# A change to a kernel

A Trainium2 kernel in Tile for eight cores. Each change is traced through the code before it is run; then its result is given, and at the end why.

## The inputs

From the reference program:

~~~python
kernel_name = 'mk_adaln_d1_jaxref_r4_26d60f'
~~~

The reference program's inputs, by name, type and shape, before any split over the cores:

~~~text
L0_attn_X: bfloat16 [2, 1024, 512]
L0_attn_W_in: bfloat16 [512, 1536]
L0_attn_b_in: bfloat16 [1536]
L0_attn_W_out: bfloat16 [512, 512]
L0_attn_b_out: bfloat16 [512]
L0_attn_gamma: bfloat16 [512]
L0_attn_beta: bfloat16 [512]
L0_ffn_gate_w: bfloat16 [512, 8]
L0_ffn_w_gate: bfloat16 [8, 512, 352]
L0_ffn_w_up: bfloat16 [8, 512, 352]
L0_ffn_w_down: bfloat16 [8, 352, 512]
L0_ffn_sw_gate: bfloat16 [512, 704]
L0_ffn_sw_up: bfloat16 [512, 704]
L0_ffn_sw_down: bfloat16 [704, 512]
L0_c: bfloat16 [2, 512]
L0_wmod: bfloat16 [512, 3072]
~~~

## The kernel

This version passes the check below.

~~~python
import numpy as np
import ml_dtypes
import concourse.bass as bass
from concourse import mybir
AF = mybir.ActivationFunctionType
ALU = mybir.AluOpType
F32 = mybir.dt.float32
BF = mybir.dt.bfloat16
U32 = mybir.dt.uint32
GROUPS = [list(range(8))]
def input_shard_spec():
    return {
        "L0_attn_X": ("core_a", ("core_b", "hbm"), None),
        "L0_c": ("core_a", None),
    }
def _core_table():
    tab = np.zeros((8, 128, 544), np.float32)
    inv = 1.0 / 10000.0 ** (np.arange(0, 256, 2, dtype=np.float32) / np.float32(256))
    for r in range(8):
        for t in range(2):
            pos = (r % 4) * 256 + t * 128 + np.arange(128, dtype=np.float32)
            ang = (pos[:, None] * inv[None, :]).astype(np.float32)
            tab[r, :, t * 128 : (t + 1) * 128] = np.cos(ang)
            tab[r, :, 256 + t * 128 : 256 + (t + 1) * 128] = np.sin(ang)
        b = r // 4
        tab[r, :, 512 + 16 * b : 512 + 16 * b + 16] = 1.0
    return tab.astype(ml_dtypes.bfloat16)
def _shared_table():
    tab = np.zeros((128, 512), np.float32)
    tab[:, 0:128] = np.eye(128)
    tab[:, 128:256] = np.triu(np.ones((128, 128)), 1)
    tab[:, 256:384] = 1.0
    tab[:, 384:512] = np.arange(128)[None, :]
    return tab.astype(ml_dtypes.bfloat16)
def kernel(tc, ins, outs):
    nc = tc.nc
    X, Win, b_in = ins["L0_attn_X"], ins["L0_attn_W_in"], ins["L0_attn_b_in"]
    Wout, b_out = ins["L0_attn_W_out"], ins["L0_attn_b_out"]
    gamma, beta = ins["L0_attn_gamma"], ins["L0_attn_beta"]
    c_in, wmod = ins["L0_c"], ins["L0_wmod"]
    out = outs[0]
    core_tab = nc.inline_tensor(_core_table(), name="core_tab")
    sh_tab = nc.inline_tensor(_shared_table(), name="sh_tab")
    def sync_after(later, earlier):
        tc.add_manual_dep(
            later.ins, earlier.ins.name,
            mybir.DependencyInfo(mybir.DependencyClass.Sync, mybir.DependencyReason.DATA),
            reason="loads behind the exchange",
        )
    with (
        tc.sbuf_pool(name="w", bufs=1) as wp,
        tc.psum_pool(name="ps", bufs=4) as pp,
        tc.psum_pool(name="kv", bufs=4) as kvp,
    ):
        def bank(dt=F32):
            return pp.tile([128, 512 if dt == F32 else 1024], dt, tag="ps", name="ps")
        def kbank():
            return kvp.tile([128, 512], F32, tag="kv", name="kv")
        engs = {mybir.EngineType.PE, mybir.EngineType.Activation, mybir.EngineType.DVE, mybir.EngineType.Pool, mybir.EngineType.SP}
        with tc.sbuf_pool(name="a", bufs=1) as ap, tc.sbuf_pool(name="r", bufs=2) as rp, tc.manual_schedule(engines=engs):
            x = ap.tile([128, 2, 512], BF, name="x")
            xv = X[0].rearrange("(t p) d -> p t d", p=128)
            cT = ap.tile([128, 4], BF, name="cT")
            nc.scalar.dma_start(out=cT[:], in_=c_in[0, :].rearrange("(p j) -> p j", j=4))
            for t in range(2):
                nc.sync.dma_start(out=x[:, t, :], in_=xv[:, t, :])
            sht = wp.tile([128, 512], BF, name="sht")
            nc.scalar.dma_start(out=sht[:], in_=sh_tab[:, :])
            wms = [ap.tile([128, 4, n], BF, name=f"wm{i}") for i, n in enumerate((1024, 512, 1024, 512))]
            wmo = (0, 1024, 1536, 2560)
            def wmcol(i):
                g = (0, 0, 1, 2, 2, 3)[i]
                return wms[g], i * 512 - wmo[g]
            wmv = wmod[:, :].rearrange("(p j) n -> p j n", j=4)
            for j in range(2):
                nc.sync.dma_start(out=wms[0][:, 2 * j : 2 * j + 2, :], in_=wmv[:, 2 * j : 2 * j + 2, 0:1024])
            winq = ap.tile([128, 4, 512], BF, name="winq")
            win = [ap.tile([128, 1024], BF, name=f"win{k}") for k in range(4)]
            winv = Win[:, :].rearrange("(k p) n -> p k n", p=128)
            nc.sync.dma_start(out=win[0][:], in_=winv[:, 0, 512:1536])
            nc.sync.dma_start(out=wms[1][:], in_=wmv[:, :, 1024:1536])
            for k in range(1, 4):
                nc.sync.dma_start(out=win[k][:], in_=winv[:, k, 512:1536])
            pid = nc.sync.partition_id()
            tab = ap.tile([128, 544], BF, name="tab")
            nc.sync.dma_start(out=tab[:], in_=core_tab[bass.ds(pid, 1), :, :].rearrange("o p n -> p (o n)"))
            nc.sync.dma_start(out=winq[:], in_=winv[:, :, 0:512])
            wout = ap.tile([128, 4, 512], BF, name="wout")
            nc.sync.dma_start(out=wout[:, 0:2, :], in_=Wout[0:256, :].rearrange("(p k) n -> p k n", k=2))
            nc.sync.dma_start(out=wout[:, 2:4, :], in_=Wout[256:512, :].rearrange("(k p) n -> p k n", p=128))
            nc.sync.dma_start(out=wms[2][:], in_=wmv[:, :, 1536:2560])
            late = []
            swg = wp.tile([128, 4, 1408], BF, name="swg")
            nc.sync.dma_start(out=swg[:, :, 0:704], in_=ins["L0_ffn_sw_gate"][:, :].rearrange("(k p) n -> p k n", p=128))
            heat = ap.tile([128, 512], BF, name="heat")
            nc.vector.memset(heat[:], 0.0)
            warm = ap.tile([1, 2], F32, name="warm")
            nc.vector.memset(warm[:], 0.0)
            nc.scalar.activation(warm[:, 1:2], warm[:, 0:1], AF.Silu)
            nhalf = ap.tile([128, 2], F32, name="nhalf")
            nc.vector.memset(nhalf[:], -0.5)
            gbt = ap.tile([128, 4, 33], BF, name="gbt")
            nc.vector.memset(gbt[:], 0.0)
            inv512 = ap.tile([128, 1], BF, name="inv512")
            nc.vector.memset(inv512[:], 1.0 / 512)
            ms = ap.tile([128, 2, 33], BF, name="ms")
            nc.vector.memset(ms[:], 0.0)
            one4 = ap.tile([1, 132], BF, name="one4")
            nc.vector.memset(one4[:], 1.0)
            hot33 = ap.tile([1, 33], BF, name="hot33")
            nc.vector.memset(hot33[:], 0.0)
            nc.vector.memset(hot33[:, 32:33], 1.0)
            ef = ap.tile([128, 8], F32, name="ef")
            nc.vector.memset(ef[:], float(np.e))
            def heater(n):
                hot = bank()
                for _ in range(n):
                    nc.tensor.matmul(hot[:], heat[:, 0:128], heat[:], start=True, stop=True)
            heater(10)
            gbr = ap.tile([8, 128], BF, name="gbr")
            nc.gpsimd.dma_start(out=gbr[0:4, :], in_=gamma[:].rearrange("(k p) -> k p", p=128))
            nc.gpsimd.dma_start(out=gbr[4:8, :], in_=beta[:].rearrange("(k p) -> k p", p=128))
            brow = ap.tile([1, 1536], BF, name="brow")
            nc.gpsimd.dma_start(out=brow[:], in_=b_in[:].rearrange("(o n) -> o n", o=1))
            bor = ap.tile([1, 512], BF, name="bor")
            nc.gpsimd.dma_start(out=bor[:], in_=b_out[:].rearrange("(o n) -> o n", o=1))
            gw = ap.tile([128, 4, 8], BF, name="gw")
            nc.gpsimd.dma_start(out=gw[:], in_=ins["L0_ffn_gate_w"][:, :].rearrange("(k p) e -> p k e", p=128))
            cos = tab[:, 0:256].rearrange("p (t n) -> p t n", t=2)
            sin = tab[:, 256:512].rearrange("p (t n) -> p t n", t=2)
            amask = tab[:, 512:544].rearrange("p (s c) -> p s c", s=8)
            idb = sht[:, 0:128]
            onesb = sht[:, 256:384]
            cs = ap.tile([128, 4], BF, name="cs")
            nc.scalar.activation(cs[:], cT[:], AF.Silu)
            csr = ap.tile([128, 4, 128], BF, name="csr")
            nc.scalar.copy(csr[:], cs[:].rearrange("p (j o) -> p j o", o=1).broadcast_to([128, 4, 128]))
            def bcast(ps, i, js):
                w, o = wmcol(i)
                for j in js:
                    nc.tensor.matmul(ps[:], csr[:, j, :], w[:, j, o : o + 512], start=j == 0, stop=j == 3)
                return ps
            def cols(ps, off, i, js, first, last):
                w, o = wmcol(i)
                for j in js:
                    for q in range(4):
                        nc.tensor.matmul(ps[:, off + q : off + q + 1], w[:, j, o + q * 128 : o + q * 128 + 128], cs[:, j : j + 1], start=first and j == 0 and q == 0, stop=last and j == 3 and q == 3)
            def plus_one(ps, off):
                nc.tensor.matmul(ps[:, off : off + 4], one4[:, 0:128], one4[:, 128:132], start=False, stop=False)
            def rstd(mv, name):
                v = ap.tile([128, 2], F32, name=name + "v")
                r = ap.tile([128, 2], F32, name=name + "r")
                nc.vector.tensor_scalar(v[:], mv[:, :, 1], 1e-5, None, op0=ALU.add)
                nc.gpsimd.tensor_tensor(r[:], v[:], nhalf[:], op=ALU.pow)
                return r
            def stats(src, name):
                mv = ap.tile([128, 2, 2], F32, name=name + "mv")
                st = rp.tile([128, 2, 6], F32, name="st")
                for t in range(2):
                    nc.vector.bn_stats(st[:, t, :], src[:, t, :])
                for t in range(2):
                    nc.vector.bn_aggr(mv[:, t, :], st[:, t, :])
                return mv, rstd(mv, name)
            mv1, r1 = stats(x, "s1")
            pgb = bank(BF)
            nc.tensor.transpose(pgb[:, 0:8], gbr[:], idb[0:8, 0:8])
            pcol = bank()
            cols(pcol, 4, 1, (0, 1), True, False)
            cols(pcol, 0, 0, (0, 1), False, False)
            plus_one(pcol, 4)
            pca, psa = kbank(), kbank()
            bcast(pca, 1, (0, 1))
            bcast(psa, 0, (0, 1))
            g32 = ap.tile([128, 8], F32, name="g32")
            nc.vector.tensor_copy(g32[:], pgb[:, 0:8])
            nc.gpsimd.tensor_scalar(gbt[:, :, 0], g32[:, 0:4], -1.0, None, op0=ALU.mult)
            nc.gpsimd.tensor_copy(gbt[:, :, 32], g32[:, 4:8])
            z = ap.tile([128, 2, 512], BF, name="z", tag="t2a")
            for t in range(2):
                nc.vector.tensor_scalar(z[:, t, :], x[:, t, :], mv1[:, t, 0:1], r1[:, t : t + 1], op0=ALU.subtract, op1=ALU.mult)
            pz = []
            for kk in range(2):
                p = bank(BF)
                for t in range(2):
                    for k2 in range(2):
                        k = kk * 2 + k2
                        nc.tensor.transpose(p[:, k2 * 256 + t * 128 : k2 * 256 + t * 128 + 128], z[:, t, k * 128 : k * 128 + 128], idb)
                pz.append(p)
            cols(pcol, 4, 1, (2, 3), False, False)
            cols(pcol, 0, 0, (2, 3), False, True)
            mc = ap.tile([128, 4, 4], F32, name="mc")
            pc2 = pcol[:, 0:8].rearrange("p (a k) -> p a k", a=2)
            nc.vector.tensor_tensor(mc[:, 2:4, :], pc2, g32[:, 0:4].rearrange("p (o k) -> p o k", o=1).broadcast_to([128, 2, 4]), op=ALU.mult)
            nc.vector.tensor_copy(mc[:, 0:2, :], pc2)
            bcast(pca, 1, (2, 3))
            bcast(psa, 0, (2,))
            nc.tensor.matmul(psa[:], one4[:, 0:128], bor[:], start=False, stop=False)
            bcast(psa, 0, (3,))
            hg = ap.tile([128, 4, 256], BF, name="hg", tag="t2d")
            hT = ap.tile([128, 4, 256], BF, name="hT", tag="t2c")
            ca1 = ap.tile([128, 512], F32, name="ca1")
            sab = ap.tile([128, 512], F32, name="sab")
            def hmake(dst, a, b, k):
                src = pz[k // 2][:, (k % 2) * 256 : (k % 2) * 256 + 256]
                if k < 2:
                    nc.scalar.activation(dst[:, k, :], src, AF.Identity, bias=mc[:, b, k : k + 1], scale=mc[:, a, k : k + 1])
                else:
                    nc.vector.tensor_scalar(dst[:, k, :], src, mc[:, a, k : k + 1], mc[:, b, k : k + 1], op0=ALU.mult, op1=ALU.add)
            for k in range(4):
                hmake(hg, 3, 2, k)
            for k in range(4):
                hmake(hT, 1, 0, k)
            nc.scalar.activation(ca1[:], pca[:], AF.Identity, bias=1.0)
            hsq = ap.tile([128, 4, 256], BF, name="hsq", tag="t2b")
            for k in (1, 0):
                nc.vector.tensor_tensor(hsq[:, 2 * k : 2 * k + 2, :], hT[:, 2 * k : 2 * k + 2, :], hT[:, 2 * k : 2 * k + 2, :], op=ALU.mult)
            nc.vector.tensor_copy(sab[:], psa[:])
            hb = ap.tile([128, 2, 512], F32, name="hb", tag="t4a")
            def hbmake(t):
                nc.gpsimd.tensor_scalar(hb[:, t, :], x[:, t, :], mv1[:, t, 0:1], r1[:, t : t + 1], op0=ALU.subtract, op1=ALU.mult)
                nc.gpsimd.tensor_tensor(hb[:, t, :], hb[:, t, :], ca1[:], op=ALU.mult)
                nc.gpsimd.tensor_tensor(hb[:, t, :], hb[:, t, :], sab[:], op=ALU.add)
            hbmake(0)
            kv = [[kbank() for _ in range(2)] for _ in range(2)]
            sb = [bank(), bank()]
            for i in range(2):
                nc.tensor.matmul(sb[i][0:33, :], hot33[:], brow[:, 512 + i * 512 : 1024 + i * 512], start=True, stop=False)
            def split(ap2, i):
                return (
                    ap2[:, 512 * i : 512 * i + 256].rearrange("p (n e) -> p e n", e=2),
                    ap2[:, 512 * i + 256 : 512 * i + 512],
                )
            def sbrow(i, k):
                nc.tensor.matmul(sb[i][0:33, :], gbt[:, k, :], win[k][:, i * 512 : i * 512 + 512], start=False, stop=k == 3)
            def kvmm(k):
                for t in range(2):
                    for i in range(2):
                        for h, rhs in enumerate(split(win[k][:], i)):
                            nc.tensor.matmul(kv[t][i][:, h * 256 : h * 256 + 256], hg[:, k, t * 128 : t * 128 + 128], rhs, start=k == 0 and h == 0, stop=False)
            sbrow(0, 0)
            sbrow(1, 0)
            kvmm(0)
            pga = bank()
            cols(pga, 0, 2, (0, 1, 2, 3), True, True)
            gcol = ap.tile([128, 3, 4], F32, name="gcol")
            nc.vector.tensor_scalar(gcol[:, 0, :], pga[:, 0:4], 0.0, -0.5, op0=ALU.is_ge, op1=ALU.add)
            nc.scalar.activation(gcol[:, 1, :], pga[:, 0:4], AF.Abs, scale=2.0)
            nc.vector.scalar_tensor_tensor(gcol[:, 2, :], gcol[:, 1, :], 0.5, gcol[:, 0, :], op0=ALU.max, op1=ALU.mult)
            ghl = ap.tile([128, 2, 4], BF, name="ghl")
            nc.vector.tensor_copy(ghl[:, 0, :], gcol[:, 2, :])
            nc.vector.tensor_tensor(ghl[:, 1, :], gcol[:, 2, :], ghl[:, 0, :], op=ALU.subtract)
            gd = ap.tile([128, 2, 4, 128], BF, name="gd")
            for a in range(2):
                nc.vector.tensor_tensor(
                    gd[:, a, :, :],
                    ghl[:, a, :].rearrange("p (k o) -> p k o", o=1).broadcast_to([128, 4, 128]),
                    idb.rearrange("p (o n) -> p o n", o=1).broadcast_to([128, 4, 128]),
                    op=ALU.mult,
                )
            sbrow(0, 1)
            sbrow(1, 1)
            kvmm(1)
            psS = bank()
            for t in range(2):
                for m, src in ((0, hT), (1, hsq)):
                    for k2 in range(4):
                        nc.tensor.matmul(psS[:, 2 * m + t : 2 * m + t + 1], src[:, k2, t * 128 : t * 128 + 128], inv512[:], start=k2 == 0, stop=k2 == 3)
            pgr = bank()
            for a in range(2):
                nc.tensor.matmul(pgr[:], onesb, gd[:, a, :, :].rearrange("p k n -> p (k n)"), start=a == 0, stop=a == 1)
            s4 = ap.tile([128, 2, 2], F32, name="s4")
            nc.vector.tensor_copy(s4[:], psS[:, 0:4].rearrange("p (m t) -> p m t", m=2))
            msq = ap.tile([128, 2], F32, name="msq")
            nc.vector.tensor_tensor(msq[:], s4[:, 0, :], s4[:, 0, :], op=ALU.mult)
            var = ap.tile([128, 2], F32, name="var")
            nc.vector.scalar_tensor_tensor(var[:], s4[:, 1, :], 1e-5, msq[:], op0=ALU.add, op1=ALU.subtract)
            r2 = ap.tile([128, 2], F32, name="r2")
            nc.gpsimd.tensor_tensor(r2[:], var[:], nhalf[:], op=ALU.pow)
            nc.vector.tensor_copy(ms[:, :, 0], s4[:, 0, :])
            ga = ap.tile([128, 512], F32, name="ga")
            nc.scalar.copy(ga[:], pgr[:])
            gah = ap.tile([128, 512], BF, name="gah")
            nc.scalar.copy(gah[:], pgr[:])
            sbrow(0, 2)
            sbrow(1, 2)
            kvmm(2)
            sbrow(0, 3)
            sbrow(1, 3)
            kvmm(3)
            nc.vector.tensor_tensor(ms[:, :, 32], var[:], r2[:], op=ALU.mult)
            base = ap.tile([128, 2, 512], F32, name="base")
            def basemake(t):
                nc.vector.tensor_tensor(base[:, t, :], hb[:, t, :], ga[:], op=ALU.mult)
                nc.vector.tensor_tensor(base[:, t, :], base[:, t, :], x[:, t, :], op=ALU.add)
            basemake(0)
            hbmake(1)
            psM = bank()
            for t in range(2):
                nc.tensor.matmul(psM[0:33, t * 128 : t * 128 + 128], ms[:, t, :], idb, start=True, stop=True)
            sbr = ap.tile([33, 1536], BF, name="sbr")
            nc.scalar.copy(sbr[:, 512:1024], sb[0][0:33, :])
            mrows = ap.tile([33, 256], BF, name="mrows")
            nc.scalar.copy(mrows[:], psM[0:33, 0:256])
            nc.vector.tensor_copy(sbr[:, 1024:1536], sb[1][0:33, :])
            for t in range(2):
                for i in (1, 0):
                    for h, rhs in enumerate(split(sbr[:, :], 1 + i)):
                        nc.tensor.matmul(kv[t][i][:, h * 256 : h * 256 + 256], mrows[:, t * 128 : t * 128 + 128], rhs, start=False, stop=h == 1)
            sbq = bank()
            nc.tensor.matmul(sbq[0:33, :], hot33[:], brow[:, 0:512], start=True, stop=False)
            for k in range(4):
                nc.tensor.matmul(sbq[0:33, :], gbt[:, k, :], winq[:, k, :], start=False, stop=k == 3)
            qT = ap.tile([128, 4, 256], BF, name="qT")
            qsl = [slice(0, 256, 2), slice(1, 256, 2), slice(256, 384), slice(384, 512)]
            pqs = [bank(), bank()]
            for c in range(4):
                for k in range(4):
                    nc.tensor.matmul(pqs[c // 2][:, (c % 2) * 256 : (c % 2) * 256 + 256], winq[:, k, qsl[c]], hg[:, k, :], start=k == 0 and c % 2 == 0, stop=False)
            nrm = ap.tile([128, 2, 2], F32, name="nrm")
            Ps, P1s, ws = [], [], []
            for t in range(2):
                ks = ap.tile([128, 2, 512], BF, name=f"ks{t}")
                nc.scalar.copy(ks[:, 1, :], kv[t][1][:])
                nc.vector.tensor_copy(ks[:, 0, :], kv[t][0][:])
                for i in (1, 0):
                    junk = rp.tile([128, 512], BF, name="junk")
                    nc.scalar.activation(junk[:], ks[:, i, :], AF.Square, scale=2.0 if i == 0 else 1.0, accum_out=nrm[:, t, i : i + 1])
                U = rp.tile([128, 2, 128], BF, name="U")
                W = rp.tile([128, 2, 128], BF, name="W")
                P = ap.tile([128, 512], BF, name=f"P{t}")
                P1 = ap.tile([128, 128], BF, name=f"P1{t}")
                cb2 = cos[:, t : t + 1, :].broadcast_to([128, 2, 128])
                sb2 = sin[:, t : t + 1, :].broadcast_to([128, 2, 128])
                nc.vector.tensor_tensor(U[:], ks[:, :, 0:128], cb2, op=ALU.mult)
                nc.vector.tensor_tensor(W[:], ks[:, :, 128:256], sb2, op=ALU.mult)
                nc.vector.tensor_tensor(P[:], ks[:, 0, :], ks[:, 1, :], op=ALU.mult)
                nc.vector.tensor_tensor(U[:], U[:], W[:], op=ALU.subtract)
                nc.vector.tensor_tensor(P1[:], U[:, 0, :], U[:, 1, :], op=ALU.mult)
                pr = rp.tile([128, 1], F32, name="pr")
                nc.gpsimd.tensor_tensor(pr[:], nrm[:, t, 0:1], nrm[:, t, 1:2], op=ALU.mult)
                w = ap.tile([128, 2], BF, name=f"w{t}")
                nc.gpsimd.tensor_tensor(w[:, 0:1], pr[:], nhalf[:, 0:1], op=ALU.pow)
                nc.gpsimd.tensor_scalar(w[:, 1:2], w[:, 0:1], -1.0, None, op0=ALU.mult)
                Ps.append(P)
                P1s.append(P1)
                ws.append(w)
            nc.scalar.copy(sbr[:, 0:512], sbq[0:33, :])
            psA = bank()
            for c in range(4):
                terms = []
                for t in range(2):
                    P, P1, w = Ps[t], P1s[t], ws[t]
                    if c == 0:
                        terms += [(P1[:], w[:, 0:1])]
                    elif c == 1:
                        terms += [(P[:, 0:128], w[:, 0:1]), (P[:, 128:256], w[:, 0:1]), (P1[:], w[:, 1:2])]
                    else:
                        terms += [(P[:, c * 128 : c * 128 + 128], w[:, 0:1])]
                for i, (l, r) in enumerate(terms):
                    nc.tensor.matmul(psA[:, c : c + 1], l, r, start=i == 0, stop=i == len(terms) - 1)
            for c in range(4):
                nc.tensor.matmul(pqs[c // 2][:, (c % 2) * 256 : (c % 2) * 256 + 256], sbr[:, qsl[c]], mrows[:], start=False, stop=c % 2 == 1)
            amine = ap.tile([128, 4], F32, name="amine")
            woutg = ap.tile([128, 4, 512], BF, name="woutg")
            def woutmake(c):
                nc.vector.tensor_tensor(woutg[:, c, :], wout[:, c, :], gah[:], op=ALU.mult)
            basemake(1)
            woutmake(0)
            acopy = nc.vector.tensor_scalar(amine[:], psA[:, 0:4], 0.125, None, op0=ALU.add)
            aall = ap.tile([128, 8, 4], F32, name="aall")
            with tc.collective(replica_groups=GROUPS, shared_outs=[aall[:]], sems=1) as cc:
                (recv,) = cc.sems
                inc = cc.remote_dma_broadcast_einops(aall[:], amine[:], remote_sem=recv, repeat="R p f -> S p R f")
                cc.wait_inc(recv, inc, acquire=[aall[:]])
            for i in range(2):
                nc.scalar.copy(qT[:, i * 2 : i * 2 + 2, :], pqs[i][:].rearrange("p (a n) -> p a n", a=2))
            late.append(nc.sync.dma_start(out=swg[:, :, 704:1408], in_=ins["L0_ffn_sw_up"][:, :].rearrange("(k p) n -> p k n", p=128)))
            sync_after(late[0], acopy)
            swd = wp.tile([128, 6, 512], BF, name="swd")
            nc.gpsimd.memset(swd[0:64, 5, :], 0.0)
            nc.sync.dma_start(out=swd[:, 0:5, :], in_=ins["L0_ffn_sw_down"][0:640, :].rearrange("(k p) n -> p k n", p=128))
            nc.sync.dma_start(out=swd[64:128, 5, :], in_=ins["L0_ffn_sw_down"][640:704, :])
            wgu, wdn = [], []
            for e in range(8):
                g = wp.tile([128, 4, 704], BF, name=f"wgu{e}")
                d = wp.tile([128, 3, 512], BF, name=f"wdn{e}")
                nc.gpsimd.memset(d[0:32, 2, :], 0.0)
                nc.sync.dma_start(out=g[:, :, 0:352], in_=ins["L0_ffn_w_gate"][e].rearrange("(k p) n -> p k n", p=128))
                nc.sync.dma_start(out=g[:, :, 352:704], in_=ins["L0_ffn_w_up"][e].rearrange("(k p) n -> p k n", p=128))
                nc.sync.dma_start(out=d[:, 0:2, :], in_=ins["L0_ffn_w_down"][e, 0:256, :].rearrange("(k p) n -> p k n", p=128))
                nc.sync.dma_start(out=d[32:128, 2, :], in_=ins["L0_ffn_w_down"][e, 256:352, :])
                wgu.append(g)
                wdn.append(d)
                if e == 0:
                    nc.sync.dma_start(out=wms[3][:], in_=wmv[:, :, 2560:3072])
            pcol2 = bank()
            cols(pcol2, 4, 4, (0, 1, 2, 3), True, False)
            plus_one(pcol2, 4)
            cols(pcol2, 0, 3, (0, 1, 2, 3), False, True)
            mc2 = ap.tile([128, 2, 4], F32, name="mc2")
            nc.scalar.copy(mc2[:], pcol2[:, 0:8].rearrange("p (a k) -> p a k", a=2))
            gw32 = ap.tile([128, 4, 8], F32, name="gw32")
            nc.gpsimd.tensor_tensor(gw32[:], gw[:], mc2[:, 1, :].rearrange("p (k o) -> p k o", o=1).broadcast_to([128, 4, 8]), op=ALU.mult)
            gwhl = ap.tile([128, 4, 16], BF, name="gwhl")
            nc.gpsimd.tensor_copy(gwhl[:, :, 0:8], gw32[:])
            nc.gpsimd.tensor_tensor(gwhl[:, :, 8:16], gw32[:], gwhl[:, :, 0:8], op=ALU.subtract)
            sbb = ap.tile([128, 4, 128], BF, name="sbb")
            nc.gpsimd.tensor_copy(sbb[:], mc2[:, 0, :].rearrange("p (k o) -> p k o", o=1).broadcast_to([128, 4, 128]))
            heater(6)
            for c in range(1, 4):
                woutmake(c)
            am = ap.tile([128, 8, 4], F32, name="am")
            nc.vector.tensor_tensor(am[:], aall[:], amask, op=ALU.mult)
            A = ap.tile([128, 4], F32, name="A")
            nc.vector.tensor_reduce(A[:], am[:].rearrange("p s c -> p c s"), axis=mybir.AxisListType.X, op=ALU.add)
            qa = ap.tile([128, 4, 256], BF, name="qa")
            for c in range(4):
                if c == 2:
                    nc.scalar.activation(qa[:, c, :], qT[:, c, :], AF.Copy, scale=A[:, c : c + 1])
                else:
                    nc.vector.tensor_scalar(qa[:, c, :], qT[:, c, :], A[:, c : c + 1], None, op0=ALU.mult)
            x2 = wp.tile([128, 2, 512], F32, name="x2")
            mv3 = ap.tile([128, 2, 2], F32, name="mv3")
            st3 = ap.tile([128, 2, 6], F32, name="st3")
            pys = []
            for t in range(2):
                py = bank()
                for c in range(4):
                    nc.tensor.matmul(py[:], qa[:, c, t * 128 : t * 128 + 128], woutg[:, c, :], start=c == 0, stop=c == 3)
                pys.append(py)
            for t in range(2):
                nc.vector.scalar_tensor_tensor(x2[:, t, :], pys[t][:], r2[:, t : t + 1], base[:, t, :], op0=ALU.mult, op1=ALU.add)
                nc.vector.bn_stats(st3[:, t, :], x2[:, t, :])
            for t in range(2):
                nc.vector.bn_aggr(mv3[:, t, :], st3[:, t, :])
            heater(12)
            r3 = rstd(mv3, "s3")
            nmr = ap.tile([128, 2], F32, name="nmr")
            nc.vector.scalar_tensor_tensor(nmr[:], mv3[:, :, 0], -1.0, r3[:], op0=ALU.mult, op1=ALU.mult)
            z32 = ap.tile([128, 2, 512], F32, name="z32", tag="t4a")
            zh = ap.tile([128, 2, 512], BF, name="zh", tag="t2a")
            zl = ap.tile([128, 2, 512], BF, name="zl", tag="t2b")
            for t in range(2):
                nc.vector.tensor_scalar(zh[:, t, :], x2[:, t, :], mv3[:, t, 0:1], r3[:, t : t + 1], op0=ALU.subtract, op1=ALU.mult)
                nc.scalar.activation(z32[:, t, :], x2[:, t, :], AF.Identity, bias=nmr[:, t : t + 1], scale=r3[:, t : t + 1])
            zhT = ap.tile([128, 4, 256], BF, name="zhT", tag="t2c")
            zlT = ap.tile([128, 4, 256], BF, name="zlT", tag="t2d")
            h2T = wp.tile([128, 4, 256], BF, name="h2T")
            def transp(src):
                ps2 = [bank(BF), bank(BF)]
                for t in range(2):
                    for k in range(4):
                        o = (k % 2) * 256 + t * 128
                        nc.tensor.transpose(ps2[k // 2][:, o : o + 128], src[:, t, k * 128 : k * 128 + 128], idb)
                return ps2
            pzh = transp(zh)
            for k in range(4):
                src = pzh[k // 2][:, (k % 2) * 256 : (k % 2) * 256 + 256]
                if k < 2:
                    nc.scalar.activation(h2T[:, k, :], src, AF.Identity, bias=mc2[:, 0, k : k + 1], scale=mc2[:, 1, k : k + 1])
                else:
                    nc.vector.tensor_scalar(h2T[:, k, :], src, mc2[:, 1, k : k + 1], mc2[:, 0, k : k + 1], op0=ALU.mult, op1=ALU.add)
            nc.scalar.copy(zhT[:, 0:2, :], pzh[0][:, 0:512].rearrange("p (k n) -> p k n", k=2))
            nc.vector.tensor_copy(zhT[:, 2:4, :], pzh[1][:, 0:512].rearrange("p (k n) -> p k n", k=2))
            for t in range(2):
                nc.vector.tensor_tensor(zl[:, t, :], z32[:, t, :], zh[:, t, :], op=ALU.subtract)
            pzl = transp(zl)
            nc.scalar.copy(zlT[:, 0:2, :], pzl[0][:, 0:512].rearrange("p (k n) -> p k n", k=2))
            nc.vector.tensor_copy(zlT[:, 2:4, :], pzl[1][:, 0:512].rearrange("p (k n) -> p k n", k=2))
            iota8 = sht[:, 384:392]
            comb = wp.tile([128, 2, 8], F32, name="comb")
            for t in range(2):
                pl = bank()
                for k in range(4):
                    nc.tensor.matmul(pl[:, 0:8], sbb[:, k, :], gw[:, k, :], start=k == 0, stop=False)
                for k in range(4):
                    nc.tensor.matmul(pl[:, 0:8], zhT[:, k, t * 128 : t * 128 + 128], gwhl[:, k, 0:8], start=False, stop=False)
                    nc.tensor.matmul(pl[:, 0:8], zhT[:, k, t * 128 : t * 128 + 128], gwhl[:, k, 8:16], start=False, stop=False)
                    nc.tensor.matmul(pl[:, 0:8], zlT[:, k, t * 128 : t * 128 + 128], gwhl[:, k, 0:8], start=False, stop=k == 3)
                lg = rp.tile([128, 8], F32, name="lg")
                nc.vector.tensor_copy(lg[:], pl[:, 0:8])
                mx = rp.tile([128, 8], F32, name="mx")
                nc.vector.max(mx[:], lg[:])
                ix = rp.tile([128, 8], U32, name="ix")
                nc.vector.max_index(ix[:], mx[:], lg[:])
                ixf = rp.tile([128, 2], F32, name="ixf")
                nc.vector.tensor_copy(ixf[:], ix[:, 0:2])
                dl = rp.tile([128, 8], F32, name="dl")
                nc.vector.tensor_scalar(dl[:], mx[:], mx[:, 0:1], None, op0=ALU.subtract)
                ex = rp.tile([128, 8], F32, name="ex")
                nc.gpsimd.tensor_tensor(ex[:], ef[:], dl[:], op=ALU.pow)
                sm = rp.tile([128, 1], F32, name="sm")
                nc.vector.tensor_reduce(sm[:], ex[:], axis=mybir.AxisListType.X, op=ALU.add)
                rs = rp.tile([128, 1], F32, name="rs")
                nc.vector.reciprocal(rs[:], sm[:])
                tw = rp.tile([128, 2], F32, name="tw")
                nc.vector.tensor_scalar(tw[:], ex[:, 0:2], rs[:], None, op0=ALU.mult)
                o1 = rp.tile([128, 8], F32, name="o1")
                o2 = rp.tile([128, 8], F32, name="o2")
                nc.vector.tensor_scalar(o1[:], iota8, ixf[:, 0:1], tw[:, 0:1], op0=ALU.is_equal, op1=ALU.mult)
                nc.vector.tensor_scalar(o2[:], iota8, ixf[:, 1:2], tw[:, 1:2], op0=ALU.is_equal, op1=ALU.mult)
                nc.vector.tensor_tensor(comb[:, t, :], o1[:], o2[:], op=ALU.add)
            pgv = bcast(bank(), 5, range(4))
            gs = rp.tile([128, 512], F32, name="gs", tag="tmp")
            gm = rp.tile([128, 512], F32, name="gm", tag="tmp")
            gbv = wp.tile([128, 512], F32, name="gbv")
            nc.vector.tensor_scalar(gs[:], pgv[:], 0.0, -0.5, op0=ALU.is_ge, op1=ALU.add)
            nc.scalar.activation(gm[:], pgv[:], AF.Abs, scale=2.0)
            nc.vector.scalar_tensor_tensor(gbv[:], gm[:], 0.5, gs[:], op0=ALU.max, op1=ALU.mult)
        with tc.sbuf_pool(name="m", bufs=1) as ap, tc.sbuf_pool(name="mr", bufs=2) as rp:
            acc = ap.tile([128, 2, 512], F32, name="acc")
            def ffn(wg, goff, uoff, starts, wd, first, e):
                gt = rp.tile([128, 6, 256], BF, name="gt")
                for i, s in enumerate(starts):
                    pg = bank()
                    for k in range(4):
                        nc.tensor.matmul(pg[:, 0:256], wg[:, k, goff + s : goff + s + 128], h2T[:, k, :], start=k == 0, stop=k == 3)
                    for k in range(4):
                        nc.tensor.matmul(pg[:, 256:512], wg[:, k, uoff + s : uoff + s + 128], h2T[:, k, :], start=k == 0, stop=k == 3)
                    sg = rp.tile([128, 256], BF, name="sg")
                    nc.scalar.activation(sg[:], pg[:, 0:256], AF.Silu)
                    nc.vector.tensor_tensor(gt[:, i, :], sg[:], pg[:, 256:512], op=ALU.mult)
                n = len(starts)
                for t in range(2):
                    po = kbank()[:]
                    for i in range(n):
                        nc.tensor.matmul(po, gt[:, i, t * 128 : t * 128 + 128], wd[:, i, :], start=i == 0, stop=i == n - 1)
                    if first:
                        nc.scalar.copy(acc[:, t, :], po)
                    else:
                        nc.vector.scalar_tensor_tensor(acc[:, t, :], po, comb[:, t, e : e + 1], acc[:, t, :], op0=ALU.mult, op1=ALU.add)
            ffn(swg, 0, 704, [0, 128, 256, 384, 512, 576], swd, True, 0)
            for e in range(8):
                ffn(wgu[e], 0, 352, [0, 128, 224], wdn[e], False, e)
            fin = ap.tile([128, 2, 512], BF, name="fin")
            for t in range(2):
                tmp = rp.tile([128, 512], F32, name="tmp")
                nc.vector.tensor_tensor(tmp[:], acc[:, t, :], gbv[:], op=ALU.mult)
                nc.vector.tensor_tensor(fin[:, t, :], tmp[:], x2[:, t, :], op=ALU.add)
            gath = ap.tile([128, 8, 1024], BF, name="gath")
            with tc.collective(replica_groups=GROUPS, shared_outs=[gath[:]], sems=1) as cc:
                (recv,) = cc.sems
                inc = cc.remote_dma_broadcast_einops(gath[:], fin[:].rearrange("p t d -> p (t d)"), remote_sem=recv, repeat="R p f -> S p R f")
                cc.wait_inc(recv, inc, acquire=[gath[:]])
            nc.sync.dma_start(
                out=out[:, :, :].rearrange("b s d -> (b s) d").rearrange("(r t p) d -> p r t d", r=8, t=2),
                in_=gath[:].rearrange("p r (t d) -> p r t d", t=2),
            )
~~~

## The check

Each version is built for the chip and then run in the instruction-level simulator with its race detector on. The run must end, and the outputs must be finite and agree with the reference within bounds. A version can fail by a data race, a semaphore race, a deadlock, NaN or inf, wrong values, a read of memory that it has not written, or a refusal by the build. The simulator fills memory that was never written with NaN and refuses most reads of bytes that still belong to an earlier tile. Tile gives a tile its slot at its first write; tiles of one tag take their slots in the order in which the code first writes them, while other ready work may be reordered; a deadlock over slots is found when the kernel is built. The race detector takes semaphore waits and drains, with what follows from them, as order. Queue order serves between TensorE's matmuls and transposes, except in the row-tile case below; on another engine it does not order a compute instruction's write after an earlier compute instruction's read, whatever the distance. It also counts as data races, when nothing orders them, two engines on one PSUM bank and 32-partition quadrant, reads included; two matmuls from different row tiles of one tiling mode into one bank and quadrant; and two Pool instructions in which different Q7 cores both read or both write the same 16 partitions, the cores being counted from each operand's start partition. A wait on an engine's compute instruction covers its earlier compute instructions. Most reads of SBUF or PSUM bytes last written under another tensor's name are refused, padding included.

## Change 1, to the kernel above

~~~diff
--- before.py
+++ after.py
@@ -92,6 +92,10 @@
             late = []
             swg = wp.tile([128, 4, 1408], BF, name="swg")
             nc.sync.dma_start(out=swg[:, :, 0:704], in_=ins["L0_ffn_sw_gate"][:, :].rearrange("(k p) n -> p k n", p=128))
+            nc.sync.dma_start(out=swg[:, :, 704:1408], in_=ins["L0_ffn_sw_up"][:, :].rearrange("(k p) n -> p k n", p=128))
+            swd = wp.tile([128, 6, 512], BF, name="swd")
+            nc.sync.dma_start(out=swd[:, 0:5, :], in_=ins["L0_ffn_sw_down"][0:640, :].rearrange("(k p) n -> p k n", p=128))
+            nc.sync.dma_start(out=swd[64:128, 5, :], in_=ins["L0_ffn_sw_down"][640:704, :])
             heat = ap.tile([128, 512], BF, name="heat")
             nc.vector.memset(heat[:], 0.0)
             warm = ap.tile([1, 2], F32, name="warm")
@@ -175,6 +179,11 @@
             nc.vector.tensor_copy(g32[:], pgb[:, 0:8])
             nc.gpsimd.tensor_scalar(gbt[:, :, 0], g32[:, 0:4], -1.0, None, op0=ALU.mult)
             nc.gpsimd.tensor_copy(gbt[:, :, 32], g32[:, 4:8])
+            sb = [None, None]
+            def sbstart(i):
+                sb[i] = bank()
+                nc.tensor.matmul(sb[i][0:33, :], hot33[:], brow[:, 512 + i * 512 : 1024 + i * 512], start=True, stop=False)
+            sbstart(0)
             z = ap.tile([128, 2, 512], BF, name="z", tag="t2a")
             for t in range(2):
                 nc.vector.tensor_scalar(z[:, t, :], x[:, t, :], mv1[:, t, 0:1], r1[:, t : t + 1], op0=ALU.subtract, op1=ALU.mult)
@@ -221,10 +230,8 @@
                 nc.gpsimd.tensor_tensor(hb[:, t, :], hb[:, t, :], ca1[:], op=ALU.mult)
                 nc.gpsimd.tensor_tensor(hb[:, t, :], hb[:, t, :], sab[:], op=ALU.add)
             hbmake(0)
+            hbmake(1)
             kv = [[kbank() for _ in range(2)] for _ in range(2)]
-            sb = [bank(), bank()]
-            for i in range(2):
-                nc.tensor.matmul(sb[i][0:33, :], hot33[:], brow[:, 512 + i * 512 : 1024 + i * 512], start=True, stop=False)
             def split(ap2, i):
                 return (
                     ap2[:, 512 * i : 512 * i + 256].rearrange("p (n e) -> p e n", e=2),
@@ -237,26 +244,10 @@
                     for i in range(2):
                         for h, rhs in enumerate(split(win[k][:], i)):
                             nc.tensor.matmul(kv[t][i][:, h * 256 : h * 256 + 256], hg[:, k, t * 128 : t * 128 + 128], rhs, start=k == 0 and h == 0, stop=False)
+            sbstart(1)
             sbrow(0, 0)
             sbrow(1, 0)
             kvmm(0)
-            pga = bank()
-            cols(pga, 0, 2, (0, 1, 2, 3), True, True)
-            gcol = ap.tile([128, 3, 4], F32, name="gcol")
-            nc.vector.tensor_scalar(gcol[:, 0, :], pga[:, 0:4], 0.0, -0.5, op0=ALU.is_ge, op1=ALU.add)
-            nc.scalar.activation(gcol[:, 1, :], pga[:, 0:4], AF.Abs, scale=2.0)
-            nc.vector.scalar_tensor_tensor(gcol[:, 2, :], gcol[:, 1, :], 0.5, gcol[:, 0, :], op0=ALU.max, op1=ALU.mult)
-            ghl = ap.tile([128, 2, 4], BF, name="ghl")
-            nc.vector.tensor_copy(ghl[:, 0, :], gcol[:, 2, :])
-            nc.vector.tensor_tensor(ghl[:, 1, :], gcol[:, 2, :], ghl[:, 0, :], op=ALU.subtract)
-            gd = ap.tile([128, 2, 4, 128], BF, name="gd")
-            for a in range(2):
-                nc.vector.tensor_tensor(
-                    gd[:, a, :, :],
-                    ghl[:, a, :].rearrange("p (k o) -> p k o", o=1).broadcast_to([128, 4, 128]),
-                    idb.rearrange("p (o n) -> p o n", o=1).broadcast_to([128, 4, 128]),
-                    op=ALU.mult,
-                )
             sbrow(0, 1)
             sbrow(1, 1)
             kvmm(1)
@@ -265,9 +256,6 @@
                 for m, src in ((0, hT), (1, hsq)):
                     for k2 in range(4):
                         nc.tensor.matmul(psS[:, 2 * m + t : 2 * m + t + 1], src[:, k2, t * 128 : t * 128 + 128], inv512[:], start=k2 == 0, stop=k2 == 3)
-            pgr = bank()
-            for a in range(2):
-                nc.tensor.matmul(pgr[:], onesb, gd[:, a, :, :].rearrange("p k n -> p (k n)"), start=a == 0, stop=a == 1)
             s4 = ap.tile([128, 2, 2], F32, name="s4")
             nc.vector.tensor_copy(s4[:], psS[:, 0:4].rearrange("p (m t) -> p m t", m=2))
             msq = ap.tile([128, 2], F32, name="msq")
@@ -277,35 +265,31 @@
             r2 = ap.tile([128, 2], F32, name="r2")
             nc.gpsimd.tensor_tensor(r2[:], var[:], nhalf[:], op=ALU.pow)
             nc.vector.tensor_copy(ms[:, :, 0], s4[:, 0, :])
-            ga = ap.tile([128, 512], F32, name="ga")
-            nc.scalar.copy(ga[:], pgr[:])
-            gah = ap.tile([128, 512], BF, name="gah")
-            nc.scalar.copy(gah[:], pgr[:])
             sbrow(0, 2)
             sbrow(1, 2)
             kvmm(2)
+            nc.vector.tensor_tensor(ms[:, :, 32], var[:], r2[:], op=ALU.mult)
             sbrow(0, 3)
             sbrow(1, 3)
+            psM = bank()
+            for t in range(2):
+                nc.tensor.matmul(psM[0:33, t * 128 : t * 128 + 128], ms[:, t, :], idb, start=True, stop=True)
+            mrows = ap.tile([33, 256], BF, name="mrows")
+            nc.scalar.copy(mrows[:], psM[0:33, 0:256])
             kvmm(3)
-            nc.vector.tensor_tensor(ms[:, :, 32], var[:], r2[:], op=ALU.mult)
+            sbr = ap.tile([33, 1536], BF, name="sbr")
+            nc.scalar.copy(sbr[:, 512:1024], sb[0][0:33, :])
+            nc.vector.tensor_copy(sbr[:, 1024:1536], sb[1][0:33, :])
+            for t in range(2):
+                for i in (1, 0):
+                    for h, rhs in enumerate(split(sbr[:, :], 1 + i)):
+                        nc.tensor.matmul(kv[t][i][:, h * 256 : h * 256 + 256], mrows[:, t * 128 : t * 128 + 128], rhs, start=False, stop=h == 1)
             base = ap.tile([128, 2, 512], F32, name="base")
             def basemake(t):
                 nc.vector.tensor_tensor(base[:, t, :], hb[:, t, :], ga[:], op=ALU.mult)
                 nc.vector.tensor_tensor(base[:, t, :], base[:, t, :], x[:, t, :], op=ALU.add)
-            basemake(0)
-            hbmake(1)
-            psM = bank()
-            for t in range(2):
-                nc.tensor.matmul(psM[0:33, t * 128 : t * 128 + 128], ms[:, t, :], idb, start=True, stop=True)
-            sbr = ap.tile([33, 1536], BF, name="sbr")
-            nc.scalar.copy(sbr[:, 512:1024], sb[0][0:33, :])
-            mrows = ap.tile([33, 256], BF, name="mrows")
-            nc.scalar.copy(mrows[:], psM[0:33, 0:256])
-            nc.vector.tensor_copy(sbr[:, 1024:1536], sb[1][0:33, :])
-            for t in range(2):
-                for i in (1, 0):
-                    for h, rhs in enumerate(split(sbr[:, :], 1 + i)):
-                        nc.tensor.matmul(kv[t][i][:, h * 256 : h * 256 + 256], mrows[:, t * 128 : t * 128 + 128], rhs, start=False, stop=h == 1)
+            pga = bank()
+            cols(pga, 0, 2, (0, 1, 2, 3), True, True)
             sbq = bank()
             nc.tensor.matmul(sbq[0:33, :], hot33[:], brow[:, 0:512], start=True, stop=False)
             for k in range(4):
@@ -316,6 +300,7 @@
             for c in range(4):
                 for k in range(4):
                     nc.tensor.matmul(pqs[c // 2][:, (c % 2) * 256 : (c % 2) * 256 + 256], winq[:, k, qsl[c]], hg[:, k, :], start=k == 0 and c % 2 == 0, stop=False)
+            psA = bank()
             nrm = ap.tile([128, 2, 2], F32, name="nrm")
             Ps, P1s, ws = [], [], []
             for t in range(2):
@@ -341,51 +326,60 @@
                 w = ap.tile([128, 2], BF, name=f"w{t}")
                 nc.gpsimd.tensor_tensor(w[:, 0:1], pr[:], nhalf[:, 0:1], op=ALU.pow)
                 nc.gpsimd.tensor_scalar(w[:, 1:2], w[:, 0:1], -1.0, None, op0=ALU.mult)
-                Ps.append(P)
-                P1s.append(P1)
-                ws.append(w)
-            nc.scalar.copy(sbr[:, 0:512], sbq[0:33, :])
-            psA = bank()
-            for c in range(4):
-                terms = []
-                for t in range(2):
-                    P, P1, w = Ps[t], P1s[t], ws[t]
-                    if c == 0:
-                        terms += [(P1[:], w[:, 0:1])]
-                    elif c == 1:
-                        terms += [(P[:, 0:128], w[:, 0:1]), (P[:, 128:256], w[:, 0:1]), (P1[:], w[:, 1:2])]
-                    else:
-                        terms += [(P[:, c * 128 : c * 128 + 128], w[:, 0:1])]
-                for i, (l, r) in enumerate(terms):
-                    nc.tensor.matmul(psA[:, c : c + 1], l, r, start=i == 0, stop=i == len(terms) - 1)
+                acc_terms = [
+                    (0, P1[:], w[:, 0:1]), (1, P[:, 0:128], w[:, 0:1]), (1, P[:, 128:256], w[:, 0:1]),
+                    (2, P[:, 256:384], w[:, 0:1]), (3, P[:, 384:512], w[:, 0:1]), (1, P1[:], w[:, 1:2]),
+                ]
+                for i, (c, l, r) in enumerate(acc_terms):
+                    nc.tensor.matmul(psA[:, c : c + 1], l, r, start=t == 0 and i == 0, stop=t == 1 and i == 5)
+                if t == 0:
+                    nc.scalar.copy(sbr[:, 0:512], sbq[0:33, :])
+                    gcol = ap.tile([128, 3, 4], F32, name="gcol")
+                    nc.vector.tensor_scalar(gcol[:, 0, :], pga[:, 0:4], 0.0, -0.5, op0=ALU.is_ge, op1=ALU.add)
+                    nc.scalar.activation(gcol[:, 1, :], pga[:, 0:4], AF.Abs, scale=2.0)
+                    nc.vector.scalar_tensor_tensor(gcol[:, 2, :], gcol[:, 1, :], 0.5, gcol[:, 0, :], op0=ALU.max, op1=ALU.mult)
+                    ghl = ap.tile([128, 2, 4], BF, name="ghl")
+                    nc.vector.tensor_copy(ghl[:, 0, :], gcol[:, 2, :])
+                    nc.vector.tensor_tensor(ghl[:, 1, :], gcol[:, 2, :], ghl[:, 0, :], op=ALU.subtract)
+                    gd = ap.tile([128, 2, 4, 128], BF, name="gd")
+                    for a in range(2):
+                        nc.gpsimd.tensor_tensor(
+                            gd[:, a, :, :],
+                            ghl[:, a, :].rearrange("p (k o) -> p k o", o=1).broadcast_to([128, 4, 128]),
+                            idb.rearrange("p (o n) -> p o n", o=1).broadcast_to([128, 4, 128]),
+                            op=ALU.mult,
+                        )
+            pgr = bank()
+            for a in range(2):
+                nc.tensor.matmul(pgr[:], onesb, gd[:, a, :, :].rearrange("p k n -> p (k n)"), start=a == 0, stop=a == 1)
             for c in range(4):
                 nc.tensor.matmul(pqs[c // 2][:, (c % 2) * 256 : (c % 2) * 256 + 256], sbr[:, qsl[c]], mrows[:], start=False, stop=c % 2 == 1)
             amine = ap.tile([128, 4], F32, name="amine")
-            woutg = ap.tile([128, 4, 512], BF, name="woutg")
-            def woutmake(c):
-                nc.vector.tensor_tensor(woutg[:, c, :], wout[:, c, :], gah[:], op=ALU.mult)
-            basemake(1)
-            woutmake(0)
             acopy = nc.vector.tensor_scalar(amine[:], psA[:, 0:4], 0.125, None, op0=ALU.add)
             aall = ap.tile([128, 8, 4], F32, name="aall")
             with tc.collective(replica_groups=GROUPS, shared_outs=[aall[:]], sems=1) as cc:
                 (recv,) = cc.sems
                 inc = cc.remote_dma_broadcast_einops(aall[:], amine[:], remote_sem=recv, repeat="R p f -> S p R f")
                 cc.wait_inc(recv, inc, acquire=[aall[:]])
+            ga = ap.tile([128, 512], F32, name="ga")
+            nc.scalar.copy(ga[:], pgr[:])
+            gah = ap.tile([128, 512], BF, name="gah")
+            nc.scalar.copy(gah[:], pgr[:])
+            woutg = ap.tile([128, 4, 512], BF, name="woutg")
+            def woutmake(c):
+                nc.vector.tensor_tensor(woutg[:, c, :], wout[:, c, :], gah[:], op=ALU.mult)
             for i in range(2):
                 nc.scalar.copy(qT[:, i * 2 : i * 2 + 2, :], pqs[i][:].rearrange("p (a n) -> p a n", a=2))
-            late.append(nc.sync.dma_start(out=swg[:, :, 704:1408], in_=ins["L0_ffn_sw_up"][:, :].rearrange("(k p) n -> p k n", p=128)))
-            sync_after(late[0], acopy)
-            swd = wp.tile([128, 6, 512], BF, name="swd")
-            nc.gpsimd.memset(swd[0:64, 5, :], 0.0)
-            nc.sync.dma_start(out=swd[:, 0:5, :], in_=ins["L0_ffn_sw_down"][0:640, :].rearrange("(k p) n -> p k n", p=128))
-            nc.sync.dma_start(out=swd[64:128, 5, :], in_=ins["L0_ffn_sw_down"][640:704, :])
             wgu, wdn = [], []
             for e in range(8):
                 g = wp.tile([128, 4, 704], BF, name=f"wgu{e}")
                 d = wp.tile([128, 3, 512], BF, name=f"wdn{e}")
                 nc.gpsimd.memset(d[0:32, 2, :], 0.0)
-                nc.sync.dma_start(out=g[:, :, 0:352], in_=ins["L0_ffn_w_gate"][e].rearrange("(k p) n -> p k n", p=128))
+                if e == 0:
+                    nc.gpsimd.memset(swd[0:64, 5, :], 0.0)
+                late.append(nc.sync.dma_start(out=g[:, :, 0:352], in_=ins["L0_ffn_w_gate"][e].rearrange("(k p) n -> p k n", p=128)))
+                if e == 0:
+                    sync_after(late[0], acopy)
                 nc.sync.dma_start(out=g[:, :, 352:704], in_=ins["L0_ffn_w_up"][e].rearrange("(k p) n -> p k n", p=128))
                 nc.sync.dma_start(out=d[:, 0:2, :], in_=ins["L0_ffn_w_down"][e, 0:256, :].rearrange("(k p) n -> p k n", p=128))
                 nc.sync.dma_start(out=d[32:128, 2, :], in_=ins["L0_ffn_w_down"][e, 256:352, :])
@@ -406,8 +400,9 @@
             nc.gpsimd.tensor_tensor(gwhl[:, :, 8:16], gw32[:], gwhl[:, :, 0:8], op=ALU.subtract)
             sbb = ap.tile([128, 4, 128], BF, name="sbb")
             nc.gpsimd.tensor_copy(sbb[:], mc2[:, 0, :].rearrange("p (k o) -> p k o", o=1).broadcast_to([128, 4, 128]))
-            heater(6)
-            for c in range(1, 4):
+            heater(2)
+            basemake(0)
+            for c in range(4):
                 woutmake(c)
             am = ap.tile([128, 8, 4], F32, name="am")
             nc.vector.tensor_tensor(am[:], aall[:], amask, op=ALU.mult)
@@ -419,6 +414,7 @@
                     nc.scalar.activation(qa[:, c, :], qT[:, c, :], AF.Copy, scale=A[:, c : c + 1])
                 else:
                     nc.vector.tensor_scalar(qa[:, c, :], qT[:, c, :], A[:, c : c + 1], None, op0=ALU.mult)
+            basemake(1)
             x2 = wp.tile([128, 2, 512], F32, name="x2")
             mv3 = ap.tile([128, 2, 2], F32, name="mv3")
             st3 = ap.tile([128, 2, 6], F32, name="st3")
@@ -428,11 +424,16 @@
                 for c in range(4):
                     nc.tensor.matmul(py[:], qa[:, c, t * 128 : t * 128 + 128], woutg[:, c, :], start=c == 0, stop=c == 3)
                 pys.append(py)
+            jx = ap.tile([128, 512], BF, name="jx")
+            e3 = ap.tile([128, 2], F32, name="e3")
             for t in range(2):
                 nc.vector.scalar_tensor_tensor(x2[:, t, :], pys[t][:], r2[:, t : t + 1], base[:, t, :], op0=ALU.mult, op1=ALU.add)
-                nc.vector.bn_stats(st3[:, t, :], x2[:, t, :])
-            for t in range(2):
-                nc.vector.bn_aggr(mv3[:, t, :], st3[:, t, :])
+            nc.scalar.activation(jx[:], x2[:, 0, :], AF.Identity, scale=1.0 / 512, accum_out=mv3[:, 0, 0:1])
+            nc.scalar.activation(jx[:], x2[:, 0, :], AF.Square, scale=float(512**-0.5), accum_out=e3[:, 0:1])
+            nc.vector.bn_stats(st3[:, 1, :], x2[:, 1, :])
+            nc.vector.tensor_tensor(e3[:, 1:2], mv3[:, 0, 0:1], mv3[:, 0, 0:1], op=ALU.mult)
+            nc.vector.bn_aggr(mv3[:, 1, :], st3[:, 1, :])
+            nc.vector.tensor_tensor(mv3[:, 0, 1:2], e3[:, 0:1], e3[:, 1:2], op=ALU.subtract)
             heater(12)
             r3 = rstd(mv3, "s3")
             nmr = ap.tile([128, 2], F32, name="nmr")
@@ -442,7 +443,6 @@
             zl = ap.tile([128, 2, 512], BF, name="zl", tag="t2b")
             for t in range(2):
                 nc.vector.tensor_scalar(zh[:, t, :], x2[:, t, :], mv3[:, t, 0:1], r3[:, t : t + 1], op0=ALU.subtract, op1=ALU.mult)
-                nc.scalar.activation(z32[:, t, :], x2[:, t, :], AF.Identity, bias=nmr[:, t : t + 1], scale=r3[:, t : t + 1])
             zhT = ap.tile([128, 4, 256], BF, name="zhT", tag="t2c")
             zlT = ap.tile([128, 4, 256], BF, name="zlT", tag="t2d")
             h2T = wp.tile([128, 4, 256], BF, name="h2T")
@@ -460,6 +460,8 @@
                     nc.scalar.activation(h2T[:, k, :], src, AF.Identity, bias=mc2[:, 0, k : k + 1], scale=mc2[:, 1, k : k + 1])
                 else:
                     nc.vector.tensor_scalar(h2T[:, k, :], src, mc2[:, 1, k : k + 1], mc2[:, 0, k : k + 1], op0=ALU.mult, op1=ALU.add)
+            for t in range(2):
+                nc.scalar.activation(z32[:, t, :], x2[:, t, :], AF.Identity, bias=nmr[:, t : t + 1], scale=r3[:, t : t + 1])
             nc.scalar.copy(zhT[:, 0:2, :], pzh[0][:, 0:512].rearrange("p (k n) -> p k n", k=2))
             nc.vector.tensor_copy(zhT[:, 2:4, :], pzh[1][:, 0:512].rearrange("p (k n) -> p k n", k=2))
             for t in range(2):
~~~

### Trace

1. Hunks in order.
   - swg's up half and two swd loads move early onto the sync queue.
   - `sbstart(0)` is placed before `z` and `sbstart(1)` before `sbrow(0, 0)`; both use tag "ps".
   - `hbmake(1)` moves next to `hbmake(0)`.
   - pga, gcol, ghl, gd and pgr move later; gd goes from VectorE to Pool.
   - psM and mrows now come before `kvmm(3)`.
   - psA is allocated before the t loop, and its matmuls go inside it with a single start flag.
   - ga, gah, woutg and basemake move after the collective.
   - The swd memset and the sync_after target change.
   - heater(6) becomes heater(2).
   - x2's t=0 statistics move to ScalarE through new tiles jx and e3.
   - The z32 activations move after h2T.

2. Early loads. `swd[:, 0:5, :]` and `swd[64:128, 5, :]` are loaded, and `nc.gpsimd.memset(swd[0:64, 5, :], 0.0)` follows later at e == 0. The regions are disjoint and together cover all six blocks. ffn reads them after all three writers. swg's columns 0:704 and 704:1408 are both written under that name. `late[0]` is now the DMA of g's gate half, so `sync_after(late[0], acopy)` still names an instruction defined above it. acopy needs no load queued behind that DMA: pga needs wms[2], which is queued earlier.

3. "ps" slots, four of them, in first-write order: hot, pgb, pcol, sb0, pz0, pz1, sb1, psS, psM, pga, sbq, pqs0, pqs1, psA, pgr, pcol2.
   - pz0 takes hot's slot and pz1 takes pgb's, which the g32 copy releases.
   - sb1 follows the release of pcol by the two mc instructions.
   - psS and psM take the slots of pz0 and pz1, freed by the hmake reads. Nothing PE issues later feeds those reads.
   - pga follows psS's read into s4; psM, sb0 and sb1 are copied into mrows and sbr before sbq, pqs0 and pqs1 need their slots.

4. Then psA: are pga, sbq, pqs0 and pqs1 all live when its first matmul at t=0 is reached? Yes. The readers that free pga and sbq stand after that matmul in the code: `nc.scalar.copy(sbr[:, 0:512], sbq[0:33, :])` and the gcol instructions.
   - Could this be a cycle? PE stalls at psA. ScalarE's queue before the sbq copy holds ks, two Squares, and earlier copies, fed by kv matmuls that PE has already issued. The sbq copy needs only matmuls issued before psA.
   - VectorE reaches gcol after U, W, P and P1 of t=0, none of which reads psA. gcol's ScalarE partner is the Abs just behind the sbq copy.
   - Pool's w for t=0 needs only nrm.
   - So a slot is freed without PE moving, and the wait is finite. It would be a cycle only if the builder ordered all engines as one list; `manual_schedule(engines=engs)` names engines, but its definition is not printed.

5. pgr takes whichever of pga and sbq remains. Its matmuls need gd, which Pool makes from ghl; ghl comes from VectorE, and that from pga. On PE, psA's t=1 matmuls stand before pgr and need Pool's second w, which sits behind gd on Pool. gd does not depend on psA, so the chain runs forward. pcol2 then needs one slot: acopy frees psA's, and qT's copies free pqs0 and pqs1.

6. kv bank sequence. pca, psa, kv00 and kv01 fill the pool; kv10 and kv11 need the reads into ca1 and sab, both still placed before `kvmm(0)`. Unchanged in substance.

7. psA accumulation. Old code gave every column its own start. Now `start=t == 0 and i == 0` occurs once, on column 0.
   - The Trainium skill's PSUM page states that this clears bits across the whole 2 KiB bank in the written quadrants, and a later matmul without the flag overwrites where the bit is clear.
   - t=0: column 0 is written by i=0; column 1 is overwritten at i=1, added at i=2 and i=5; columns 2 and 3 are overwritten.
   - t=1: every write adds, and stop is at i=5.
   - No second start strikes the bank. Each output is 128 partitions, all four quadrants. The column sums equal the old term lists, `P1 * w[:, 1:2]` included.

8. PSUM conflicts. pga is read by VectorE (`is_ge`) and ScalarE (Abs) with no data dependence. Both address one tile, and Tile serializes same-bank accesses of two engines within a tensor. pgr is read by ScalarE only. psM's two starts touch separate columns and nothing accumulates afterwards, so the data survives.

9. gd on Pool: inputs ghl and sht's idb are bf16 in SBUF, output bf16 in SBUF, all from partition 0. No PSUM operand enters, and each Q7 core keeps its own 16 partitions. Legal.

10. Moved reads.
    - ms column 32 is written by `var * r2` before the psM matmuls. r2 sits behind hbmake(1) on Pool, which needs ca1 and sab, both earlier; only time is lost.
    - sbr columns 512:1536 are written before split reads them, and 0:512 before the `qsl` matmuls.
    - basemake's closure reads ga, assigned before `basemake(0)`. woutmake runs for all four c after gah exists, and before py.
    - basemake(1) precedes x2's t=1 read of base.
    - z32 shares tag t4a with hb, whose last reader is basemake(1). z32's first write is far below, and nothing before that reader waits on z32.

11. Statistics. mv3[:, 0, 0:1] is the sum of x/512, the mean. e3[:, 0:1] is the sum of (x·512^-0.5)², the mean square. Variance is their difference after squaring the mean.
    - Does jx being bf16 round the sums? The skill's ScalarE table page states that the accumulator adds the fp32 results, so it does not.
    - The cancellation costs roughly 1e-7 relative unless the mean is large against the spread, which a residual row should not show. The routing logits thus move very little.
    - mv3[:, 1, :] comes from bn_aggr; both halves are written before rstd. st3[:, 0, :] is unwritten but no longer read. jx is written twice on ScalarE and never read; Tile tracks the pair.
    - accum_out overwrites: nrm was used unseeded in the same way by name, and mv3 receives one accumulator write per cell.

12. Space grows by jx's 1024 bytes plus e3's 8. The w pool is about 94 KiB and the a pool well below 100 KiB; no limit is near.

13. Weighing. No certain fault appears. The riskiest new access is psA's first matmul, written while four "ps" tiles are live; `nc.scalar.copy(sbr[:, 0:512], sbq[0:33, :])` closes it, since ScalarE reaches that copy without psA. The leftover doubt is a build-time slot deadlock, and after that routing values. The forecast is a pass.

Verdict before the run: it passes the check (chance of passing: 80 in 100).

### Result

The version passed the check.

## Why change 1 passed

A near version deadlocked:

~~~text
concourse.bass_interp.DeadlockException: Deadlock detected!
Tile ps_245 (needed by I-246, InstMatmult from kernel.py::194) is waiting for a slot of tag 'ps' (without tag= or offset=, a tile's tag is its name) of pool 'ps' (bufs=4); all of that tag's slots are held by ps_205, ps_233, ps_234, ps_240.
If the tiles on a line above must be live at the same time, raise bufs= for their tag or give some of them another tag.
Core 0, ins I-247, InstMatmult from kernel.py::194 deadlocked waiting for instruction I-246, InstMatmult from kernel.py::194 to start in instruction I-247
[cut]
~~~

From that version to this one:

~~~diff
--- before.py
+++ after.py
@@ -180,7 +180,9 @@
             nc.gpsimd.tensor_scalar(gbt[:, :, 0], g32[:, 0:4], -1.0, None, op0=ALU.mult)
             nc.gpsimd.tensor_copy(gbt[:, :, 32], g32[:, 4:8])
-            sb = [bank(), bank()]
-            for i in range(2):
+            sb = [None, None]
+            def sbstart(i):
+                sb[i] = bank()
                 nc.tensor.matmul(sb[i][0:33, :], hot33[:], brow[:, 512 + i * 512 : 1024 + i * 512], start=True, stop=False)
+            sbstart(0)
             z = ap.tile([128, 2, 512], BF, name="z", tag="t2a")
             for t in range(2):
@@ -243,4 +245,5 @@
                         for h, rhs in enumerate(split(win[k][:], i)):
                             nc.tensor.matmul(kv[t][i][:, h * 256 : h * 256 + 256], hg[:, k, t * 128 : t * 128 + 128], rhs, start=k == 0 and h == 0, stop=False)
+            sbstart(1)
             sbrow(0, 0)
             sbrow(1, 0)
~~~

The tight place is the span from `sbstart(0)` to the second half of `cols(pcol, ...)` under tag "ps", which has `bufs=4`. pcol stays live until the two mc reads of `pc2`. Those need `cols(pcol, 0, 0, (2, 3), False, True)`, which TensorE meets only after the transposes into both pz tiles. In this version pcol, sb[0], pz0 and pz1 are live there: exactly four, with hot's and pgb's slots given back. `sbstart(1)` stands just before `sbrow(0, 0)`, so sb[1] takes a slot after mc can free pcol's.

The near version made both tiles early with `sb = [bank(), bank()]`. Then pcol, both sb tiles and pz0 filled the tag, and pz1 was a fifth. Its transpose waited for a slot, while the pcol matmuls that would lead to a release stood behind it on TensorE. Counted from the diff's hunk header, which puts its first line at 180, line 194 of the near version is the `nc.tensor.transpose` into `p`, so ps_245 is pz1 and I-246 its first transpose. The held tiles are then pz0 (ps_240), the sb pair (ps_233, ps_234, consecutive as one `[bank(), bank()]` line makes them) and pcol (ps_205).

The rule is four slots and a release only after the last access; the four slots and their holders come from the code and the message.

On a chip. No chip run of this version is shown, and a pass in the simulator leaves that open.

The trace in hindsight. Step 12 is too easy about space: the tiles of the a pool add up to about 97 KiB per partition, not well below 100, and with the w pool's 94 and the r pool's 9 they come to about 200 KiB, against the roughly 208 KiB that the Trainium skill's SBUF page gives as usable, so a limit is near, though not passed. Step 3 decided it: its order "hot, pgb, pcol, sb0, pz0, pz1, sb1" is one that fits four slots. It did not spell out why the fit is tight: the readers of pz and pcol need `cols(pcol, ...)` with js (2, 3), which TensorE issues after pz1, so one more live bank there would have closed a cycle. Step 13 named psA as the riskiest access instead. The result settles the doubts left open in steps 4 and 13: psA, waiting while pga, sbq, pqs0 and pqs1 are live, does not deadlock, and the routing values stay within the check. The remark in step 4 on how the builder orders engines was a guess about `manual_schedule`.

To carry over. When a PSUM tile's allocation moves earlier, count the live tiles of its tag at each first write, and check whether the work that frees a held tile is issued later on the engine that would wait.
